# A change to a kernel

A Trainium2 kernel in Tile. Each change is traced through the code before it is run; then its result is given, and at the end why.

## The inputs

From the reference program:

~~~python
kernel_name = 'mk_adj_resnorm_d2_adj_64_948a06'
~~~

The reference program's inputs, by name, type and shape:

~~~text
x: float32 [128, 128, 64]
adj: float32 [128, 128, 128]
L0_gnn_W1: float32 [128, 192]
L0_gnn_b1: float32 [192]
L0_gnn_W2: float32 [192, 64]
L0_gnn_b2: float32 [64]
L1_gnn_W1: float32 [64, 64]
L1_gnn_b1: float32 [64]
L1_gnn_W2: float32 [64, 64]
L1_gnn_b2: float32 [64]
L1_gnn_W_ih: float32 [192, 64]
L1_gnn_b_ih: float32 [192]
L1_gnn_W_hh: float32 [192, 64]
L1_gnn_b_hh: float32 [192]
~~~

## The kernel

This version passes the check below.

~~~python
from contextlib import ExitStack
import concourse.bass as bass
import concourse.tile as tile
from concourse import mybir
from concourse.masks import make_identity, make_upper_triangular
from concourse._compat import with_exitstack
F32 = mybir.dt.float32
BF16 = mybir.dt.bfloat16
I32 = mybir.dt.int32
AF = mybir.ActivationFunctionType
ALU = mybir.AluOpType
AX = mybir.AxisListType
N = 128
F = 64
H = 192
HC = 96
G = 4
K = 64
W0 = 8
W1 = 4
C = 2
CH = 2
BIGR = 2.0 ** 23
EPS = 1e-5
PER = 100000
TIMETABLE = {
    "load": (-268618,), "masks": (-266066,), "ranks": (-232900, -232900), "degrees": (-257102, -254423),
    "turned": (-224742, -220574), "counts": (-234901,), "offsets": (-217678, -211964, -197704, -192380, -189932),
    "owners": (-35894, -35894), "places": (-179586, -177714),
    "pieces": (-221915, -212465, -212465, -212025, -212025, -210034, -207896, -206287, -204509, -201502, -201502),
    "others": (-93885, -63613), "values0": (-168677, -168312, -168312), "pick0": (-187243, -177588, -157318, -147219),
    "pick1": (-101562, -99096), "over0": (-86465, -86465), "over2": (-91716, -89070), "base0": (-71690,),
    "base1": (-115079,), "base2": (-74898,), "base3": (-66289,), "together0": (-90368, -86071, -54801),
    "sums0": (-16639, -16639, -6895), "joined0": (-42043,), "joined2": (-9054,),
    "together1": (-31159, -22707, -22707), "together2": (-54332, -29252, -26680), "sums2": (-10324, -7550, -6743),
    "together3": (-14410, -11697, -11388), "second": (1322, 1729, 6614, 12070, 12714, 14947), "turn": (17589, 19125),
    "message1": (22148, 22871), "message2": (24221, 25357), "message3": (34134, 47496),
    "gates": (52002, 52335, 59212, 59212, 60471, 61641),
    "update": (63484, 134926, 134926, 146356, 147450, 212137, 231447, 236648, 276814),
    "seed0": (-137838, -111380, -107532, -90909, -89996, -88760, -70167, -48540),
    "gather0": (-132826, -123102, -109699, -102053, -101463, -95122, -90696, -82750, -82750, -77811, -77618, -69952,
        -66122, -48012, -38905, -32104), "keep0": (-129922, -97944, -81962, -65602),
    "reduce": (-116740, -102949, -100299, -89511, -89215, -81357, -75312, -71801, -69013, -44762, -33692, -24596),
    "seed1": (-80653, -43141), "gather1": (-77673, -72671, -67801, -55447, -41338, -33923, -28108, -20295),
    "keep1": (-76545, -38998), "reduce1": (-70927, -59829, -52180, -31003, -23063, -16037),
}
SETUP = (-227883, -212853, -185033, -155144, -101231, 22249)
FIRST = {
    "load": (-236749, -176840), "masks": (-192323,), "ranks": (-160512, -153527), "degrees": (-172354, -159518),
    "turned": (-108605, -102394), "counts": (-146837,), "offsets": (-115482, -109556, -106790, -103472, -99536),
    "places": (-98687, -93949),
    "pieces": (-169807, -166786, -164278, -164278, -164278, -164278, -158634, -152826, -143767, -142875, -113691),
    "values0": (-148521, -139633, -130220), "pick0": (-141784, -133982, -133982, -103074), "pick1": (-92485, -74065),
    "over0": (-88306, -87641),
}
@with_exitstack
def adj_resnorm_kernel(
    ctx: ExitStack,
    tc: tile.TileContext,
    x: bass.AP,
    xT: bass.AP,
    adjT: bass.AP,
    w1: bass.AP,
    b1: bass.AP,
    w2: bass.AP,
    b2: bass.AP,
    g_w1: bass.AP,
    g_b1: bass.AP,
    g_w2: bass.AP,
    g_b2: bass.AP,
    w_ihT: bass.AP,
    b_ih: bass.AP,
    w_hhT: bass.AP,
    b_hh: bass.AP,
    out: bass.AP,
):
    nc = tc.nc
    NB = x.shape[1]
    ng = NB // G
    const = ctx.enter_context(tc.tile_pool(name="const", bufs=1))
    ident = const.tile([N, N], F32, name="ident")
    ident_h = const.tile([N, N], BF16, name="ident_h")
    minus = const.tile([N, N], BF16, name="minus")
    upper = const.tile([N, N], F32, name="upper")
    incl = const.tile([N, N], BF16, name="incl")
    incl2 = const.tile([N, N], BF16, name="incl2")
    strict = const.tile([N, N], BF16, name="strict")
    strict_w = const.tile([N, N], BF16, name="strict_w")
    halves = const.tile([N, 2], BF16, name="halves")
    ones_h = const.tile([N, N], BF16, name="ones_h")
    zeros = const.tile([N, 512], BF16, name="zeros")
    nhalf = const.tile([N, G], F32, name="nhalf")
    nseg_all = const.tile([N, NB], BF16, name="nseg_all")
    iota = const.tile([N, N], BF16, name="iota")
    step = const.tile([N, N], BF16, name="step")
    ramp = const.tile([N, W0 + W1, N], BF16, name="ramp")
    wab = const.tile([N, 2, H], F32, name="wab")
    wall = const.tile([N, 2 * H], F32, name="wall")
    w2c = const.tile([N, 2, F], F32, name="w2c")
    b1c = const.tile([N, 2], F32, name="b1c")
    b2bc = const.tile([N, F], F32, name="b2bc")
    NBI = H + 256 + F
    bias = const.tile([N, NBI], F32, name="bias")
    three = const.tile([N, NBI], BF16, name="three")
    bi = const.tile([N, H], F32, name="bi")
    b1r, bias3, gb2 = three[:, 0:H], three[:, H : H + 256], three[:, H + 256 : NBI]
    gw1 = const.tile([N, N], F32, name="gw1")
    gw2 = const.tile([N, N], F32, name="gw2")
    gb1 = const.tile([N, 1], F32, name="gb1")
    wm = const.tile([N, H], F32, name="wm")
    wx = const.tile([N, H], F32, name="wx")
    def each(t, n):
        return t.rearrange("p (o c) -> p o c", o=1).to_broadcast([t.shape[0], n, t.shape[1]])
    def three_rows(cs, piece, at):
        for c in range(3):
            nc.vector.tensor_copy(piece[:, cs], bias[:, cs])
            if c == 0:
                nc.vector.tensor_scalar(three[:, cs], piece[:, cs], at[:, c : c + 1], None, ALU.mult)
            else:
                nc.vector.scalar_tensor_tensor(
                    out=three[:, cs], in0=piece[:, cs], scalar=at[:, c : c + 1], in1=three[:, cs],
                    op0=ALU.mult, op1=ALU.add,
                )
            if c < 2:
                nc.vector.tensor_sub(bias[:, cs], bias[:, cs], piece[:, cs])
    def setup(ps_g, ps_w):
        def spread(t, src):
            nc.sync.dma_start(t, src.rearrange("(o n) -> o n", o=1).to_broadcast(list(t.shape)))
        for h in range(2):
            nc.sync.dma_start(wab[h * F : (h + 1) * F], w1.rearrange("(c f) h -> f c h", c=2))
        yield
        nc.vector.memset(bias, 0.0)
        nc.sync.dma_start(w2c[:, 0, :], w2[0:N])
        for h in range(2):
            nc.sync.dma_start(w2c[h * F : (h + 1) * F, 1, :], w2[N:H])
        spread(bias[0:3, 0:H], b1)
        spread(bias[F : F + 3, 0 : H - N], b1[N:H])
        spread(bias[F : F + 3, H - N : H], b1[0:N])
        nc.sync.dma_start(b1c[:, 0:1], b1[0:N].rearrange("(h o) -> h o", o=1))
        nc.sync.dma_start(b1c[0:F, 1:2], b1[N:H].rearrange("(h o) -> h o", o=1))
        make_identity(nc, ident)
        make_upper_triangular(nc, upper)
        nc.gpsimd.memset(nhalf, -0.5)
        for i in range(W0 + W1):
            nc.gpsimd.memset(ramp[:, i, :], 2.0 * i + 1.0)
        nc.vector.memset(ones_h, 1.0)
        nc.vector.memset(zeros, 0.0)
        nc.vector.memset(halves, 0.0)
        for h in range(2):
            nc.vector.memset(halves[h * K : (h + 1) * K, h : h + 1], 1.0)
        nc.vector.tensor_copy(ident_h, ident)
        nc.vector.tensor_scalar_mul(minus, ident, -1.0)
        nc.vector.tensor_sub(strict, upper, ident)
        nc.vector.scalar_tensor_tensor(out=incl2, in0=strict, scalar=2.0, in1=ident_h, op0=ALU.mult, op1=ALU.add)
        nc.vector.memset(incl2[0:K, K:N], 0.0)
        nc.vector.tensor_scalar_mul(strict_w, strict, -2.0 * W1)
        nc.vector.tensor_copy(incl, upper)
        nc.vector.tensor_copy(step, ident)
        nc.vector.tensor_sub(step[:, 1:N], ident[:, 1:N], ident[:, 0 : N - 1])
        at = const.tile([N, 3], F32, name="at")
        nc.vector.tensor_add(at, ident[:, 0:3], ident[:, F : F + 3])
        nc.vector.memset(gw1, 0.0)
        nc.vector.memset(gw2, 0.0)
        for i in range(3):
            p = ps_g.tile([N, 2, 512], F32, tag="g", name="pv")
            for c in range(2):
                nc.tensor.matmul(p[:, c, :], ones_h, zeros, start=True, stop=True)
        ips = ps_w.tile([N, N], F32, tag="w", name="ips")
        nc.tensor.matmul(ips, ones_h, strict, start=True, stop=True)
        yield
        nc.vector.tensor_add(wall[0:F, 0:H], wab[0:F, 0, :], wab[0:F, 1, :])
        nc.vector.tensor_scalar_mul(wall[0:F, H : 2 * H], wab[0:F, 1, :], -1.0)
        for o, c in ((0, slice(N, H)), (H - N, slice(0, N))):
            k = c.stop - c.start
            nc.vector.tensor_add(wall[F:N, o : o + k], wab[F:N, 0, c], wab[F:N, 1, c])
            nc.vector.tensor_scalar_mul(wall[F:N, H + o : H + o + k], wab[F:N, 1, c], -1.0)
        nc.vector.tensor_copy(iota, ips)
        yield
        piece = const.tile([N, NBI], BF16, name="piece")
        three_rows(slice(0, H), piece, at)
        yield
        for t, src in ((gw1, g_w1), (gw2, g_w2)):
            for h in range(2):
                nc.sync.dma_start(t[h * F : (h + 1) * F, h * F : (h + 1) * F], src)
        spread(bi, b_ih)
        spread(bias[:, H + F : H + 256], b_hh)
        spread(bias[:, H + 256 : NBI], g_b2)
        spread(b2bc, b2)
        for h in range(2):
            hs = slice(h * F, (h + 1) * F)
            nc.sync.dma_start(gb1[hs], g_b1.rearrange("(h o) -> h o", o=1))
            nc.sync.dma_start(wm[hs, 0:F], w_ihT[:, 128:H])
            nc.sync.dma_start(wm[hs, F:H], w_ihT[:, 0:128])
            nc.sync.dma_start(wx[hs, :], w_hhT)
        yield
        nc.vector.tensor_copy(bias[:, H : H + F], bi[:, 128:H])
        nc.vector.tensor_add(bias[:, H + F : 2 * H], bias[:, H + F : 2 * H], bi[:, 0:128])
        nc.vector.tensor_scalar_mul(bias[:, H + 256 : NBI], bias[:, H + 256 : NBI], 0.5)
        three_rows(slice(H, NBI), piece, at)
    def wide(t, n, w=F):
        return t.rearrange("p (g o) -> p g o", o=1).to_broadcast([N, n, w])
    def made(s, key, pool, shape, dtype, **how):
        if key not in s:
            s[key] = pool.tile(shape, dtype, **how)
        return s[key]
    def tail_parts(s, work, ps_w, n, store):
        name = s["name"]
        side = nc.vector if name == str(ng - 1) else nc.gpsimd
        def layernorm(y, tag, into):
            stats = work.tile([N, n, 6], F32, tag="st" + tag, name=f"stats{tag}_{name}")
            mv = work.tile([N, n, 2], F32, tag="mv" + tag, name=f"mv{tag}_{name}")
            for i in range(n):
                nc.vector.bn_stats(stats[:, i, :], y[:, i, :])
            for i in range(n):
                nc.vector.bn_aggr(mv[:, i, :], stats[:, i, :])
            yield
            ve = work.tile([N, n], F32, tag="ve" + tag, name=f"ve{tag}_{name}")
            nc.gpsimd.tensor_scalar(ve, mv[:, :, 1], EPS, None, ALU.add)
            nm = work.tile([N, n], F32, tag="nm" + tag, name=f"nm{tag}_{name}")
            nc.gpsimd.tensor_scalar(nm, mv[:, :, 0], -1.0, None, ALU.mult)
            rs = work.tile([N, n], F32, tag="rs" + tag, name=f"rs{tag}_{name}")
            nc.gpsimd.tensor_tensor(rs, ve, nhalf[:, 0:n], ALU.pow)
            yield
            nc.gpsimd.tensor_tensor(nm, nm, rs, ALU.mult)
            yield
            s[into] = work.tile([N, n, F], F32, tag=into, name=f"{into}_{name}")
            for i in range(n):
                nc.scalar.activation(
                    s[into][:, i, :], y[:, i, :], AF.Identity, bias=nm[:, i : i + 1], scale=rs[:, i : i + 1]
                )
        def filler(n):
            if name == str(ng - 1):
                p = s["spare"]
                for i in range(n):
                    nc.tensor.matmul(p, ones_h, zeros, start=True, stop=True)
        def second():
            ps = [ps_w.tile([N, 2, F], F32, tag="w", name=f"pw{name}") for h in range(2)]
            hm = s["hmT"]
            for i in range(n):
                nc.tensor.matmul(ps[i % 2][:, i // 2, :], hm[:, i // 2, i % 2, :], w2c[:, 0, :], start=i < 2, stop=False)
            yield
            for i in range(n):
                hs = slice(i % 2 * F, (i % 2 + 1) * F)
                nc.tensor.matmul(ps[i % 2][:, i // 2, :], hm[hs, i // 2, 2, :], w2c[hs, 1, :], start=False, stop=i >= 2)
            yield
            y = work.tile([N, n, F], F32, tag="y0", name=f"y0_{name}")
            for h in range(2):
                nc.vector.tensor_add(y[:, h:n:2, :], ps[h], s["t4"][:, h:n:2, :])
            filler(9)
            yield from layernorm(y, "0", "x1")
        def turn():
            p = ps_w.tile([N, 2, N], F32, tag="w", name=f"pt{name}")
            for i in range(2):
                nc.tensor.transpose(p[:, i, :], s["x1"][:, 2 * i : 2 * i + 2, :], ident)
            yield
            filler(2)
            s["x1T"] = work.tile([N, 2, N], F32, tag="x1T", name=f"x1T{name}")
            nc.scalar.copy(s["x1T"], p)
        def message1():
            p = ps_w.tile([N, 2, N], F32, tag="w", name=f"pm{name}")
            nc.tensor.matmul(p, gw1, s["x1T"], start=True, stop=True)
            yield
            filler(2)
            s["m1"] = work.tile([N, 2, N], F32, tag="m1", name=f"m1_{name}")
            nc.scalar.activation(s["m1"], p, AF.Relu, bias=gb1)
        def message2():
            p = ps_w.tile([N, n, F], F32, tag="w", name=f"pn{name}")
            nc.tensor.matmul(p, ones_h, each(gb2, n), start=True, stop=False)
            for i in range(2):
                nc.tensor.matmul(p[:, 2 * i : 2 * i + 2, :], s["m1"][:, i, :], gw2, start=False, stop=i == 1)
            yield
            filler(1)
            s["m2"] = work.tile([N, n, F], F32, tag="m2", name=f"m2_{name}")
            nc.scalar.activation(s["m2"], p, AF.Relu)
        def message3():
            p = ps_w.tile([N, 2, N], F32, tag="w", name=f"pa{name}")
            for i in range(2):
                for h in range(2):
                    nc.tensor.matmul(
                        p[h * F : (h + 1) * F, i, :], s["m2"][:, 2 * i + h, :], s["adjT"][:, 2 * i + h, :],
                        start=True, stop=True,
                    )
            yield
            filler(1)
            s["mT"] = work.tile([N, 2, N], F32, tag="mT", name=f"mT{name}")
            nc.scalar.activation(s["mT"], p, AF.Relu)
        def gates():
            ps = [ps_w.tile([N, 2, 256], F32, tag="w", name=f"pg{name}") for h in range(2)]
            hs = [slice(h * F, (h + 1) * F) for h in range(2)]
            for h in range(2):
                nc.tensor.matmul(ps[h], ones_h[hs[h]], each(bias3[hs[h]], 2), start=True, stop=False)
            for i in range(2):
                for h in range(2):
                    nc.tensor.matmul(ps[h][:, i, F:256], s["x1T"][hs[h], i, :], wx[hs[h]], start=False, stop=False)
                for h in range(2):
                    nc.tensor.matmul(ps[h][:, i, 0:H], s["mT"][hs[h], i, :], wm[hs[h]], start=False, stop=i == 1)
                yield
            s["rz"] = work.tile([N, n, 128], F32, tag="rz", name=f"rz{name}")
            s["n"] = work.tile([N, n, F], F32, tag="n", name=f"n_{name}")
            t = work.tile([N, n, F], F32, tag="rh", name=f"rh{name}")
            for h in range(2):
                gs = slice(h, n, 2)
                nc.scalar.activation(s["rz"][:, gs], ps[h][:, :, F:H], AF.Sigmoid)
                yield
                nc.vector.tensor_mul(t[:, gs], s["rz"][:, gs, 0:F], ps[h][:, :, H:256])
                nc.vector.tensor_add(s["n"][:, gs], ps[h][:, :, 0:F], t[:, gs])
                yield
        def update():
            t = work.tile([N, n, F], F32, tag="tn", name=f"tn{name}")
            nc.scalar.activation(t, s["n"], AF.Tanh)
            yield
            a = work.tile([N, n, F], F32, tag="ua", name=f"ua{name}")
            side.tensor_tensor(a, s["x1"], t, ALU.subtract)
            yield
            b = work.tile([N, n, F], F32, tag="ub", name=f"ub{name}")
            side.tensor_tensor(b, a, s["rz"][:, :, F:128], ALU.mult)
            yield
            c = work.tile([N, n, F], F32, tag="uc", name=f"uc{name}")
            side.tensor_tensor(c, b, t, ALU.add)
            yield
            y = work.tile([N, n, F], F32, tag="y1", name=f"y1_{name}")
            side.tensor_tensor(y, c, s["x1"], ALU.add)
            yield
            yield from layernorm(y, "1", "o")
            store(s["o"])
        parts = {"second": second, "turn": turn, "message1": message1, "message2": message2, "message3": message3}
        parts["gates"] = gates
        parts["update"] = update
        return parts
    with ExitStack() as fast:
        loads = fast.enter_context(tc.tile_pool(name="loads", bufs=4))
        prep = fast.enter_context(tc.tile_pool(name="prep", bufs=2))
        main = fast.enter_context(tc.tile_pool(name="main", bufs=4))
        work = fast.enter_context(tc.tile_pool(name="work", bufs=2))
        ps_g = fast.enter_context(tc.tile_pool(name="ps_g", bufs=3, space=bass.MemoryType.PSUM))
        ps_w = fast.enter_context(tc.tile_pool(name="ps_w", bufs=2, space=bass.MemoryType.PSUM))
        def loading(s):
            def part():
                g = s["g"]
                gs = slice(g * G, (g + 1) * G)
                s["adjT"] = loads.tile([N, G, N], F32, tag="adjT", name=f"adjT{g}")
                nc.sync.dma_start(s["adjT"], adjT[:, gs, :])
                if g == 0:
                    yield
                s["xT"] = loads.tile([N, 2, N], F32, tag="xT", name=f"xT{g}")
                for h in range(2):
                    nc.sync.dma_start(s["xT"][h * F : (h + 1) * F], xT[:, g * G + h : (g + 1) * G : 2, :])
                s["x"] = loads.tile([N, G, F], F32, tag="x", name=f"x{g}")
                nc.sync.dma_start(s["x"], x[:, gs, :])
                yield
            return part
        def prep_parts(s):
            g = s["g"]
            def masks():
                s["maskT"] = prep.tile([N, G, N], BF16, tag="maskT", name=f"maskT{g}", bufs=3)
                nc.gpsimd.tensor_scalar(s["maskT"], s["adjT"], 0.0, None, ALU.is_gt)
                yield
            def ranks():
                p = ps_w.tile([N, G, N], F32, tag="w", name=f"pc{g}")
                nc.tensor.matmul(p, incl2, s["maskT"], start=True, stop=True)
                yield
                s["rankT"] = prep.tile([N, G, N], BF16, tag="rankT", name=f"rankT{g}")
                nc.scalar.copy(s["rankT"], p)
            def degrees():
                p = ps_w.tile([N, G, 2], F32, tag="w", name=f"pd{g}")
                for i in range(G):
                    nc.tensor.matmul(p[:, i, :], s["maskT"][:, i, :], halves, start=True, stop=True)
                yield
                s["deg"] = prep.tile([N, G], F32, tag="deg", name=f"deg{g}", bufs=3)
                nc.vector.tensor_reduce(s["deg"], p, AX.X, ALU.add)
                s["larger"] = prep.tile([N, G], F32, tag="larger", name=f"larger{g}")
                nc.vector.tensor_reduce(s["larger"], p, AX.X, ALU.max)
            def counts():
                up = prep.tile([N, G], F32, tag="up", name=f"up{g}")
                less = (W1 - 1) / (2.0 * W1)
                nc.gpsimd.tensor_scalar(up, s["larger"], 1.0 / W1, less - float(W0) / W1, ALU.mult, ALU.add)
                rnd = prep.tile([N, G], F32, tag="rnd", name=f"rnd{g}")
                nc.gpsimd.tensor_scalar(rnd, up, less, BIGR, ALU.max, ALU.add)
                s["nseg"] = nseg_all[:, g * G : (g + 1) * G]
                nc.gpsimd.tensor_scalar(s["nseg"], rnd, BIGR, None, ALU.subtract)
                tot = prep.tile([N, G], F32, tag="tot", name=f"tot{g}")
                nc.gpsimd.tensor_scalar(tot, s["nseg"], 2.0 * W1, 2.0 * W0, ALU.mult, ALU.add)
                s["npad"] = prep.tile([N, G], F32, tag="npad", name=f"npad{g}")
                nc.gpsimd.tensor_tensor(s["npad"], tot, s["deg"], ALU.subtract)
                yield
            def offsets():
                p = ps_w.tile([N, 2, G], F32, tag="w", name=f"po{g}")
                for c, m in enumerate((strict, incl)):
                    nc.tensor.matmul(p[:, c, :], m, s["nseg"], start=True, stop=True)
                yield
                off = prep.tile([N, G], F32, tag="off", name=f"off{g}")
                nc.scalar.copy(off, p[:, 1, :])
                s["woff"] = prep.tile([N, G], BF16, tag="woff", name=f"woff{g}")
                nc.scalar.mul(s["woff"], p[:, 0, :], 2.0 * W1)
                yield
                s["till"] = prep.tile([N, G, N], BF16, tag="till", name=f"till{g}")
                for i in range(G):
                    nc.gpsimd.tensor_scalar(s["till"][:, i, :], iota, off[:, i : i + 1], None, ALU.is_lt)
                yield
                p = s["po"] = ps_w.tile([N, G, N], F32, tag="w", name=f"pp{g}")
                nc.tensor.matmul(p, step, s["till"], start=True, stop=True)
                yield
                s["own"] = prep.tile([N, G, N], BF16, tag="own", name=f"own{g}")
                nc.scalar.copy(s["own"], s["po"])
                s["own32"] = prep.tile([N, G, N], F32, tag="own32", name=f"own32_{g}")
                nc.scalar.copy(s["own32"], s["po"])
            def others():
                s["t4"] = prep.tile([N, G, F], F32, tag="t4", name=f"t4_{g}", bufs=3)
                nc.gpsimd.tensor_tensor(s["t4"], each(b2bc, G), wide(s["deg"], G), ALU.mult)
                yield
                nc.gpsimd.tensor_tensor(s["t4"], s["t4"], s["x"], ALU.add)
            def turned():
                p = ps_w.tile([N, G, N], BF16, tag="w", name=f"pr{g}")
                for i in range(G):
                    nc.tensor.transpose(p[:, i, :], s["rankT"][:, i, :], ident_h)
                yield
                s["rank"] = prep.tile([N, G, N], BF16, tag="rank", name=f"rank{g}")
                nc.scalar.copy(s["rank"], p)
            def owners():
                p = ps_w.tile([N, G, N], BF16, tag="w", name=f"pq{g}")
                for i in range(G):
                    nc.tensor.transpose(p[:, i, :], s["own"][:, i, :], ident_h)
                yield
                s["ownT"] = prep.tile([N, G, N], F32, tag="ownT", name=f"ownT{g}")
                nc.scalar.copy(s["ownT"], p)
            def places():
                p = ps_w.tile([N, G, N], F32, tag="w", name=f"ps{g}")
                nc.tensor.matmul(
                    p, ones_h, strict_w.rearrange("p (o n) -> p o n", o=1).to_broadcast([N, G, N]), start=True, stop=False
                )
                for i in range(G):
                    nc.tensor.matmul(
                        p[:, i, :], s["woff"][:, i : i + 1].to_broadcast([N, N]), s["own"][:, i, :], start=False, stop=False
                    )
                    nc.tensor.matmul(p[:, i, :], s["rank"][:, i, :], s["own"][:, i, :], start=False, stop=i == G - 1)
                yield
                s["place"] = prep.tile([N, G, N], BF16, tag="place", name=f"place{g}")
                nc.scalar.copy(s["place"], p)
            def equal(name, rows, src, first):
                n = rows.stop - rows.start
                nc.vector.tensor_tensor(
                    s[name][:, rows],
                    s[src].rearrange("p (o g) n -> p o g n", o=1).to_broadcast([N, n, G, N]),
                    ramp[:, first : first + n].rearrange("p (n o) r -> p n o r", o=1).to_broadcast([N, n, G, N]),
                    ALU.is_equal,
                )
            def pick0():
                s["pick0"] = prep.tile([N, W0, G, N], BF16, tag="pick0", name=f"pick0_{g}")
                for a in range(0, W0, 2 * C):
                    equal("pick0", slice(a, a + 2 * C), "rankT", a)
                    yield
                v = s["pick0"].rearrange("p (q h c) g n -> p q h c g n", q=2, h=2)
                for q in range(2):
                    nc.vector.tensor_tensor(v[:, q, 1], v[:, q, 1], v[:, q, 0], ALU.subtract)
                    yield
            def pick1():
                s["pick1"] = prep.tile([N, 2 * W1 - 1, G, N], BF16, tag="pick1", name=f"pick1_{g}")
                equal("pick1", slice(0, W1), "place", W0)
                yield
                p = s["pick1"]
                nc.vector.tensor_tensor(p[:, W1:], p[:, 1:W1], p[:, 0 : W1 - 1], ALU.subtract)
                yield
            def projected(ps, cols):
                for i in range(2):
                    for h in range(2):
                        ks = slice(h * F, (h + 1) * F)
                        nc.tensor.matmul(
                            ps[h][:, i, :], s["xT"][ks, i, :], wall[ks, cols], start=i == 0, stop=False,
                            skip_group_check=True,
                        )
            def values():
                ps = [ps_w.tile([N, 2, H], F32, tag="w", name=f"pu{g}") for h in range(2)]
                projected(ps, slice(0, H))
                for h in range(2):
                    ks = slice(h * F, (h + 1) * F)
                    nc.tensor.matmul(ps[h], ones_h[ks], each(b1r[ks], 2), start=False, stop=True, skip_group_check=True)
                yield
                for h in range(2):
                    u = made(s, "u", prep, [N, G, H], F32, tag="u", name=f"u{g}")
                    nc.scalar.copy(u[:, h::2, :], ps[h])
                    yield
            def pieces():
                p = ps_g.tile([N, 2, 512], F32, tag="g", name="pv")
                ps = [view(p)[:, h] for h in range(2)]
                projected(ps, slice(H, 2 * H))
                yield
                b = [prep.tile([N, G, H], BF16, tag=f"b{c}", name=f"b{c}_{g}") for c in range(3)]
                s["b0"], s["b1"], s["b2"] = b
                for c in range(3):
                    for h in range(2):
                        nc.scalar.copy(b[c][:, h::2, :], ps[h])
                        yield
                    for h in range(2 if c < 2 else 0):
                        nc.tensor.matmul(
                            ps[h], minus, b[c][:, h::2, :], start=False, stop=c == 1, skip_group_check=True
                        )
                        yield
            return {
                "masks": masks, "ranks": ranks, "degrees": degrees, "counts": counts, "offsets": offsets,
                "turned": turned, "owners": owners, "places": places, "pieces": pieces, "others": others,
                "pick0": pick0, "pick1": pick1, "values0": values,
            }
        nu = (W0 // C, W1)
        order = [(i, k) for i in range(G) for k in range(nu[0])], [(q, k) for q in range(G // 2) for k in range(nu[1])]
        def view(p):
            return p[:, :, 0 : C * H].rearrange("p c (b h) -> p c b h", b=C)
        def seeds(s, t):
            def part():
                for i, k in order[t]:
                    if k % (CH, W1)[t]:
                        continue
                    p = s["pv", t, i, k // CH if t == 0 else 0] = ps_g.tile([N, 2, 512], F32, tag="g", name="pv")
                    v = view(p)
                    if t:
                        src = s["us", i].rearrange("p (c b) h -> p c b h", c=1)
                    else:
                        src = s["u"][:, i, :].rearrange("p (c b h) -> p c b h", c=1, b=1)
                    nc.scalar.copy(v, src.to_broadcast(list(v.shape)))
                    yield
            return part
        def over(s, i0):
            def part():
                g = s["g"]
                p = ps_w.tile([N, 2, H], F32, tag="w", name=f"pz{g}")
                for i in range(2):
                    nc.tensor.matmul(
                        p[:, i, :], s["own32"][:, i0 + i, :], s["u"][:, i0 + i, :], start=True, stop=True
                    )
                yield
                us = main.tile([N, 2, H], F32, tag="us", name=f"us{g}")
                s["us", i0 // 2] = us
                nc.scalar.copy(us, p)
            return part
        def gathers(s, t):
            def part():
                for i, k in order[t]:
                    v = view(s["pv", t, i, k // CH if t == 0 else 0])
                    for j in range(C):
                        pick, gr = (s["pick1"][:, k and W1 - 1 + k, 2 * i + j, :], 2 * i + j) if t else (s["pick0"][:, C * k + j, i, :], i)
                        for c in range(3):
                            for h in range(2):
                                ks = slice(h * K, (h + 1) * K)
                                nc.tensor.matmul(
                                    v[:, h, j, :], pick[ks], s[f"b{c}"][ks, gr, :],
                                    start=False, stop=c == 2, skip_group_check=True,
                                )
                    yield
            return part
        def kept(s, t, i):
            if t:
                return s["acc1", i]
            return s["acc0", i // 2][:, i % 2]
        def keeps(s, t):
            def part():
                for i in range((G, G // 2)[t]):
                    if t:
                        s["acc1", i] = main.tile([N, 2, C, H], F32, tag="acc1", name=f"acc1_{s['g']}")
                    else:
                        made(s, ("acc0", i // 2), main, [N, 2, 2, C, H], F32, tag="acc0", name=f"acc0_{s['g']}")
                    nc.scalar.activation(kept(s, t, i), view(s["pv", t, i, 0]), AF.Relu)
                    yield
            return part
        def adds(s, t):
            def part():
                for i, k in order[t]:
                    if k:
                        a = kept(s, t, i)
                        nc.vector.scalar_tensor_tensor(
                            out=a, in0=view(s["pv", t, i, k // CH if t == 0 else 0]), scalar=0.0, in1=a,
                            op0=ALU.max, op1=ALU.add,
                        )
                        yield
            return part
        def base(s, i):
            def part():
                nb = s["nb", i] = main.tile([N, H], F32, tag="nb", name=f"nb{s['g']}")
                nc.scalar.activation(nb, s["u"][:, i, :], AF.Relu, scale=s["npad"][:, i : i + 1])
                yield
            return part
        def together(s, i):
            def part():
                f = kept(s, 0, i)
                nc.gpsimd.tensor_tensor(f[:, 0], f[:, 0], f[:, 1], ALU.add)
                yield
                nc.gpsimd.tensor_tensor(f[:, 0, 0], f[:, 0, 0], f[:, 0, 1], ALU.add)
                yield
                fs = made(s, ("fs", i // 2), main, [N, 2, H], F32, tag="fs", name=f"fs{s['g']}")
                nc.gpsimd.tensor_tensor(fs[:, i % 2], f[:, 0, 0], s["nb", i], ALU.subtract)
                yield
            return part
        def joined(s, q):
            def part():
                f = kept(s, 1, q)
                nc.gpsimd.tensor_tensor(f[:, 0], f[:, 0], f[:, 1], ALU.add)
                yield
            return part
        def sums(s, i0):
            def part():
                g, q = s["g"], i0 // 2
                p = ps_w.tile([N, 3, N], F32, tag="w", name=f"ph{g}")
                fs = s["fs", q].rearrange("p b h -> p (b h)")
                for i, c in ((0, 0), (1, 2), (2, 1)):
                    nc.tensor.matmul(
                        p[:, i, :], fs[:, c * N : (c + 1) * N], ident, start=i == 0, stop=False, is_transpose=True,
                        skip_group_check=True,
                    )
                yield
                a = kept(s, 1, q)
                for i in range(2):
                    nc.tensor.matmul(
                        p[:, i, :], a[:, 0, i, i * F : i * F + N], s["ownT"][:, i0 + i, :], start=False, stop=True,
                        skip_group_check=True,
                    )
                for i in range(2):
                    nc.tensor.matmul(
                        p[i * F : (i + 1) * F, 2, :], a[:, 0, i, (1 - i) * N : (1 - i) * N + F], s["ownT"][:, i0 + i, :],
                        start=False, stop=True, skip_group_check=True,
                    )
                yield
                hmT = made(s, "hmT", main, [N, 2, 3, N], F32, tag="hmT", name=f"hmT{g}", bufs=2)
                nc.scalar.copy(hmT[:, q], p)
            return part
        def spare(s):
            def part():
                s["spare"] = ps_g.tile([N, 2, 512], F32, tag="g", name="spare")[:, 0, :]
                yield
            return part
        states = [{"g": g, "name": str(g)} for g in range(ng)]
        def storer(g):
            return lambda o: nc.sync.dma_start(out[:, g * G : (g + 1) * G, :], o)
        plan = {}
        name, g, run = "setup", -1, setup(ps_g, ps_w)
        for t in SETUP:
            plan.setdefault(t, []).append(run)
        for g in range(ng):
            s = states[g]
            parts = {"load": loading(s), **prep_parts(s), **tail_parts(s, work, ps_w, G, storer(g))}
            for t in range(2):
                parts.update({f"seed{t}": seeds(s, t), f"gather{t}": gathers(s, t), f"keep{t}": keeps(s, t)})
                parts["reduce" if t == 0 else "reduce1"] = adds(s, t)
            if g == ng - 1:
                parts["spare"] = spare(s)
            for i in range(G):
                parts.update({f"base{i}": base(s, i), f"together{i}": together(s, i)})
            for i in (0, 2):
                parts.update({f"over{i}": over(s, i), f"sums{i}": sums(s, i), f"joined{i}": joined(s, i // 2)})
            if g == ng - 1:
                plan.setdefault(g * PER + TIMETABLE["reduce"][-1] + 1, []).append(parts["spare"]())
            for name, times in TIMETABLE.items():
                if g == 0 and name in FIRST:
                    times = FIRST[name] + times[len(FIRST[name]) :]
                run = parts[name]()
                for t in times:
                    plan.setdefault(g * PER + t, []).append(run)
        with tc.manual_schedule():
            for t in sorted(plan):
                for run in plan[t]:
                    next(run, None)
    with ExitStack() as slow:
        one = slow.enter_context(tc.tile_pool(name="one", bufs=1))
        ps_o = slow.enter_context(tc.tile_pool(name="ps_o", bufs=1, space=bass.MemoryType.PSUM))
        ps_t = slow.enter_context(tc.tile_pool(name="ps_t", bufs=2, space=bass.MemoryType.PSUM))
        pt = ps_o.tile([1, NB], F32, name="pt")
        nc.tensor.matmul(pt, ones_h[:, 0:1], nseg_all, start=True, stop=True)
        most = one.tile([1, 1], F32, name="most")
        nc.vector.tensor_reduce(most, pt, AX.X, ALU.max)
        most_i = one.tile([1, 1], I32, name="most_i")
        nc.vector.tensor_copy(most_i, most)
        flag = nc.values_load(most_i, min_val=0, max_val=N * N)
        with tc.If(flag > N):
            with tc.For_i(0, NB, 1) as b:
                bs = bass.ds(b, 1)
                s = {"name": "d", "adjT": one.tile([N, G, N], F32, name="d_adjT")}
                hmT = s["hmT"] = one.tile([N, 2, 3, N], F32, name="d_hmT")
                s["t4"] = one.tile([N, G, F], F32, name="d_t4")
                for t in (s["adjT"], hmT, s["t4"]):
                    nc.vector.memset(t, 0.0)
                nc.sync.dma_start(s["adjT"][:, 0:1], adjT[:, bs, :])
                s["x"] = one.tile([N, 1, F], F32, name="d_x")
                nc.sync.dma_start(s["x"], x[:, bs, :])
                dxT = one.tile([F, 1, N], F32, name="d_xT")
                nc.sync.dma_start(dxT, xT[:, bs, :])
                maskT = one.tile([N, N], BF16, name="d_maskT")
                nc.vector.tensor_scalar(maskT, s["adjT"][:, 0, :], 0.0, None, ALU.is_gt)
                pm = ps_o.tile([N, N], BF16, tag="m", name="d_pm")
                nc.tensor.transpose(pm, maskT, ident_h)
                mask = one.tile([N, N], BF16, name="d_mask")
                nc.vector.tensor_copy(mask, pm)
                deg = one.tile([N, 1], F32, name="d_deg")
                nc.vector.tensor_reduce(deg, mask, AX.X, ALU.add)
                pd = ps_o.tile([N, N], F32, tag="d", name="d_pd")
                nc.tensor.matmul(pd, ones_h, maskT, start=True, stop=True)
                degb = one.tile([N, N], F32, name="d_degb")
                nc.vector.tensor_copy(degb, pd)
                cs = [slice(0, N), slice(0, F)]
                u, nu, v, total = [], [], [], []
                for c in range(2):
                    k = cs[c].stop
                    for what, at in ((u, c * N), (v, H + c * N)):
                        p = ps_o.tile([N, N], F32, tag="d", name="d_p")
                        nc.tensor.matmul(p[cs[c]], wall[0:F, at : at + k], dxT[:, 0, :], start=True, stop=True)
                        t = one.tile([k, N], F32, name=f"d_uv{at}")
                        if at < H:
                            nc.vector.tensor_scalar(t, p[cs[c]], b1c[cs[c], c : c + 1], None, ALU.add)
                        else:
                            nc.vector.tensor_copy(t, p[cs[c]])
                        what.append(t)
                    t = one.tile([k, N], F32, name=f"d_nu{c}")
                    nc.vector.tensor_scalar_mul(t, u[c], -1.0)
                    nu.append(t)
                    total.append(one.tile([k, N], F32, name=f"d_acc{c}"))
                for j in range(N):
                    m = ps_o.tile([N, N], F32, tag="j", name="d_m", bufs=3)
                    nc.tensor.matmul(m, ident_h[:, j : j + 1].to_broadcast([N, N]), mask, start=True, stop=True)
                    for c in range(2):
                        o = one.tile([cs[c].stop, N], F32, tag=f"junk{c}", name="d_junk", bufs=2)
                        nc.vector.scalar_tensor_tensor(
                            out=o, in0=v[c], scalar=nu[c][:, j : j + 1], in1=m[cs[c]],
                            op0=ALU.max, op1=ALU.mult, accum_out=total[c][:, j : j + 1],
                        )
                for c in range(2):
                    t = one.tile([cs[c].stop, N], F32, tag=f"nd{c}", name="d_nd")
                    nc.vector.tensor_mul(t, u[c], degb[cs[c]])
                    nc.vector.tensor_add(t, t, total[c])
                    nc.vector.tensor_copy(hmT[cs[c], 0, 2 * c, :], t)
                nc.vector.scalar_tensor_tensor(
                    out=s["t4"][:, 0, :], in0=b2bc, scalar=deg, in1=s["x"][:, 0, :], op0=ALU.mult, op1=ALU.add
                )
                for part in tail_parts(s, one, ps_t, G, lambda o: nc.sync.dma_start(out[:, bs, :], o[:, 0:1])).values():
                    for _ in part():
                        pass
def kernel(**inputs):
    import numpy as np
    import concourse.bacc as bacc
    from concourse.bass_utils import run_bass_kernel_spmd
    a = {name: np.asarray(v) for name, v in inputs.items()}
    order = np.argsort([bin(i).count("1") % 2 for i in range(N)], kind="stable")
    a["x"] = a["x"][:, order]
    a["adj"] = a["adj"][:, order][:, :, order]
    laid = [
        ("x", a["x"].transpose(1, 0, 2)),
        ("xT", a["x"].transpose(2, 0, 1)),
        ("adjT", a["adj"].transpose(2, 0, 1)),
        ("w1", a["L0_gnn_W1"]),
        ("b1", a["L0_gnn_b1"]),
        ("w2", a["L0_gnn_W2"]),
        ("b2", a["L0_gnn_b2"]),
        ("g_w1", a["L1_gnn_W1"]),
        ("g_b1", a["L1_gnn_b1"]),
        ("g_w2", a["L1_gnn_W2"]),
        ("g_b2", a["L1_gnn_b2"]),
        ("w_ihT", a["L1_gnn_W_ih"].T),
        ("b_ih", a["L1_gnn_b_ih"]),
        ("w_hhT", a["L1_gnn_W_hh"].T),
        ("b_hh", a["L1_gnn_b_hh"]),
    ]
    nc = bacc.Bacc("TRN2", target_bir_lowering=False, num_devices=1)
    arrays, args = {}, []
    for name, v in laid:
        v = np.ascontiguousarray(v)
        arrays[f"in_{name}_dram"] = v
        args.append(
            nc.dram_tensor(f"in_{name}_dram", v.shape, mybir.dt.from_np(v.dtype), kind="ExternalInput").ap()
        )
    nb = a["x"].shape[0]
    args.append(nc.dram_tensor("out_dram", (N, nb, F), F32, kind="ExternalOutput").ap())
    with tile.TileContext(nc) as tc:
        adj_resnorm_kernel(tc, *args)
    r = run_bass_kernel_spmd(nc, [arrays], core_ids=[0])
    return np.ascontiguousarray(r.results[0]["out_dram"].transpose(1, 0, 2)[:, np.argsort(order)])
~~~

## The check

Each version is built for the chip and then run in the instruction-level simulator with its race detector on. The run must end, and the outputs must be finite and agree with the reference within bounds. A version can fail by a data race, a semaphore race, a deadlock, NaN or inf, wrong values, a read of memory that it has not written, or a refusal by the build. The simulator fills memory that was never written with NaN and refuses most reads of bytes that still belong to an earlier tile. Tile gives a tile its slot at its first write; tiles of one tag take their slots in the order in which the code first writes them, while other ready work may be reordered; a deadlock over slots is found when the kernel is built.

## Change 1, to the kernel above

~~~diff
--- before.py
+++ after.py
@@ -24,34 +24,35 @@
 EPS = 1e-5
 PER = 100000
 TIMETABLE = {
-    "load": (-268618,), "masks": (-266066,), "ranks": (-232900, -232900), "degrees": (-257102, -254423),
-    "turned": (-224742, -220574), "counts": (-234901,), "offsets": (-217678, -211964, -197704, -192380, -189932),
-    "owners": (-35894, -35894), "places": (-179586, -177714),
-    "pieces": (-221915, -212465, -212465, -212025, -212025, -210034, -207896, -206287, -204509, -201502, -201502),
-    "others": (-93885, -63613), "values0": (-168677, -168312, -168312), "pick0": (-187243, -177588, -157318, -147219),
-    "pick1": (-101562, -99096), "over0": (-86465, -86465), "over2": (-91716, -89070), "base0": (-71690,),
-    "base1": (-115079,), "base2": (-74898,), "base3": (-66289,), "together0": (-90368, -86071, -54801),
-    "sums0": (-16639, -16639, -6895), "joined0": (-42043,), "joined2": (-9054,),
-    "together1": (-31159, -22707, -22707), "together2": (-54332, -29252, -26680), "sums2": (-10324, -7550, -6743),
-    "together3": (-14410, -11697, -11388), "second": (1322, 1729, 6614, 12070, 12714, 14947), "turn": (17589, 19125),
-    "message1": (22148, 22871), "message2": (24221, 25357), "message3": (34134, 47496),
-    "gates": (52002, 52335, 59212, 59212, 60471, 61641),
-    "update": (63484, 134926, 134926, 146356, 147450, 212137, 231447, 236648, 276814),
-    "seed0": (-137838, -111380, -107532, -90909, -89996, -88760, -70167, -48540),
-    "gather0": (-132826, -123102, -109699, -102053, -101463, -95122, -90696, -82750, -82750, -77811, -77618, -69952,
-        -66122, -48012, -38905, -32104), "keep0": (-129922, -97944, -81962, -65602),
-    "reduce": (-116740, -102949, -100299, -89511, -89215, -81357, -75312, -71801, -69013, -44762, -33692, -24596),
-    "seed1": (-80653, -43141), "gather1": (-77673, -72671, -67801, -55447, -41338, -33923, -28108, -20295),
-    "keep1": (-76545, -38998), "reduce1": (-70927, -59829, -52180, -31003, -23063, -16037),
+    "load": (-314315,), "masks": (-311269,), "ranks": (-281416, -279535), "degrees": (-308187, -306446),
+    "turned": (-216977, -18671), "counts": (-281475,), "offsets": (-278362, -266464, -265598, -235959, -228391),
+    "owners": (-114645, -103252), "places": (-216789, -211240),
+    "pieces": (-273038, -256927, -256090, -255753, -254760, -253942, -253284, -252972, -247923, -246753, -246417),
+    "others": (-48642, -38879), "values0": (-204357, -202299, -202101), "pick0": (-247137, -218030, -194494, -155013),
+    "pick1": (-206068, -139567), "over0": (-120619, -120619), "over2": (-131924, -127127), "base0": (-101199,),
+    "base1": (-102633,), "base2": (-96559,), "base3": (-101881,), "together0": (-134369, -125773, -76972),
+    "sums0": (-73878, -56171, -50536), "joined0": (-65395,), "joined2": (-53183,),
+    "together1": (-94218, -93539, -86531), "together2": (-94335, -73037, -68500), "sums2": (-55924, -50305, -47321),
+    "together3": (-61616, -60030, -56147), "second": (-42274, -40624, -38722, -25150, -24368, -16967),
+    "turn": (-16540, -16540), "message1": (-10666, -8304), "message2": (-6900, -6900), "message3": (-968, 987),
+    "gates": (8385, 8385, 8385, 9129, 11738, 16452),
+    "update": (29284, 59775, 77080, 90142, 95754, 98858, 188885, 191998, 237400),
+    "seed0": (-180512, -155698, -150193, -133964, -129794, -125285, -102887, -97382),
+    "gather0": (-179308, -160035, -154379, -146286, -146286, -140618, -129197, -117272, -117053, -111617, -111617,
+        -105650, -102042, -100325, -90953, -79402), "keep0": (-169743, -141798, -116680, -101316),
+    "reduce": (-153421, -149190, -144739, -137648, -129147, -115457, -108253, -106534, -104490, -97870, -83890,
+        -79398), "seed1": (-110899, -97109),
+    "gather1": (-110262, -105807, -103429, -100737, -91128, -81296, -75692, -69470), "keep1": (-107690, -84784),
+    "reduce1": (-105273, -102912, -99738, -80132, -70830, -63420),
 }
-SETUP = (-227883, -212853, -185033, -155144, -101231, 22249)
+SETUP = (-333823, -264135, -222944, -213662, -154103, -8690)
 FIRST = {
-    "load": (-236749, -176840), "masks": (-192323,), "ranks": (-160512, -153527), "degrees": (-172354, -159518),
-    "turned": (-108605, -102394), "counts": (-146837,), "offsets": (-115482, -109556, -106790, -103472, -99536),
-    "places": (-98687, -93949),
-    "pieces": (-169807, -166786, -164278, -164278, -164278, -164278, -158634, -152826, -143767, -142875, -113691),
-    "values0": (-148521, -139633, -130220), "pick0": (-141784, -133982, -133982, -103074), "pick1": (-92485, -74065),
-    "over0": (-88306, -87641),
+    "load": (-271395, -221883), "masks": (-232310,), "ranks": (-209286, -196168), "degrees": (-223048, -223048),
+    "turned": (-146650, -97829), "counts": (-190683,), "offsets": (-167728, -154503, -154503, -148847, -143308),
+    "places": (-127603, -127603),
+    "pieces": (-219515, -208038, -199294, -194740, -192183, -189935, -189798, -189169, -188701, -181475, -175675),
+    "values0": (-189241, -187451, -179983), "pick0": (-187474, -178440, -165813, -152460),
+    "pick1": (-116502, -108854), "over0": (-113117, -111941),
 }
 @with_exitstack
 def adj_resnorm_kernel(
@@ -388,14 +389,11 @@
                 for c, m in enumerate((strict, incl)):
                     nc.tensor.matmul(p[:, c, :], m, s["nseg"], start=True, stop=True)
                 yield
-                off = prep.tile([N, G], F32, tag="off", name=f"off{g}")
-                nc.scalar.copy(off, p[:, 1, :])
                 s["woff"] = prep.tile([N, G], BF16, tag="woff", name=f"woff{g}")
                 nc.scalar.mul(s["woff"], p[:, 0, :], 2.0 * W1)
                 yield
                 s["till"] = prep.tile([N, G, N], BF16, tag="till", name=f"till{g}")
-                for i in range(G):
-                    nc.gpsimd.tensor_scalar(s["till"][:, i, :], iota, off[:, i : i + 1], None, ALU.is_lt)
+                nc.vector.tensor_tensor(s["till"], each(iota, G), wide(p[:, 1, :], G, N), ALU.is_lt)
                 yield
                 p = s["po"] = ps_w.tile([N, G, N], F32, tag="w", name=f"pp{g}")
                 nc.tensor.matmul(p, step, s["till"], start=True, stop=True)
@@ -410,19 +408,15 @@
                 yield
                 nc.gpsimd.tensor_tensor(s["t4"], s["t4"], s["x"], ALU.add)
             def turned():
-                p = ps_w.tile([N, G, N], BF16, tag="w", name=f"pr{g}")
-                for i in range(G):
-                    nc.tensor.transpose(p[:, i, :], s["rankT"][:, i, :], ident_h)
-                yield
                 s["rank"] = prep.tile([N, G, N], BF16, tag="rank", name=f"rank{g}")
-                nc.scalar.copy(s["rank"], p)
+                nc.sync.dma_start_transpose(s["rank"], s["rankT"].rearrange("p g n -> p (g n)"))
+                yield
             def owners():
-                p = ps_w.tile([N, G, N], BF16, tag="w", name=f"pq{g}")
-                for i in range(G):
-                    nc.tensor.transpose(p[:, i, :], s["own"][:, i, :], ident_h)
+                t = prep.tile([N, G, N], BF16, tag="ownTh", name=f"ownTh{g}", bufs=1)
+                nc.sync.dma_start_transpose(t, s["own"].rearrange("p g n -> p (g n)"))
                 yield
                 s["ownT"] = prep.tile([N, G, N], F32, tag="ownT", name=f"ownT{g}")
-                nc.scalar.copy(s["ownT"], p)
+                nc.scalar.copy(s["ownT"], t)
             def places():
                 p = ps_w.tile([N, G, N], F32, tag="w", name=f"ps{g}")
                 nc.tensor.matmul(
~~~

### Trace

1. Hunks in order.
- TIMETABLE, SETUP and FIRST get new call times. This changes the order in which every generator step is emitted, and so the lifetimes in tag "w" (2 slots), tag "g" (3 slots of two banks) and the SBUF tags.
- `offsets`: `off` and its copy go; four GpSimd compares become one `nc.vector.tensor_tensor` that reads `p[:, 1, :]` in PSUM, so that "w" tile lives one step longer.
- `turned`: PE transposes, a "w" tile and a scalar copy become one `dma_start_transpose` into `rank`.
- `owners`: likewise, through a new tag `ownTh` (bufs=1, bf16, 1 KiB per partition), then a scalar copy into fp32 `ownT`.

2. Is each generator called often enough? `turned` has its whole body before its one `yield`, so its first call does all and the second is empty. `owners` does its DMA in call 1 and the copy in call 2. `gates` needs six calls and gets 8385, 8385, 8385, 9129, 11738, 16452. `pieces` needs eleven and has eleven in both tables. `offsets` needs five and has five.

3. Tag "w" in steady state, times modulo 100000, first write to last read:
- gates 8385–16452 (two tiles); ranks 18584–20465; offsets' first tile 21638–34402.
- sums0 26122–49464; sums2 44076–52679; second 57726–61278 (two); pp 64041–71609.
- over2 68076–72873; over0 79381; places 83211–88760; turn 83460; message1 89334–91696.
- degrees 91813–93554; message2 93100; values 95643–97899 (two); message3 99032–987.

Never more than two are live. The extended offsets tile overlaps sums0 only, and sums2 starts after 34402. Taking the slots in strict turn also works: each third tile starts after the first one's last read.

4. "w" in the start-up. `ips` lives from -264135 to -222944, and degrees of group 0 at -223048 is the second tile. Group 0 ranks (-209286 to -196168) overlaps group 1 degrees (-208187 to -206446). Group 0 values holds two from -189241, frees one at -187451 and the other at -179983; group 1 ranks comes at -181416, so two are live. Group 1 offsets (-178362 to -165598) overlaps group 0 offsets (-167728 to -154503). Group 1 pp ends at -128391, before group 0 places at -127603 joins over2 (-131924 to -127127). Group 1 places (-116789) meets over0 (-113117) only. No slot cycle.

5. Tag "g". A seed for `(i,0)` is freed by reduce k=1, one for `(i,2)` by k=3. At -180512 the previous group's s7 (to -179398) and q1 (to -163420) plus s0 make three. The next group's pieces at -173038 makes q1, s0, pieces. s1 at -155698 has s0 and pieces beside it; s2 at -150193 follows s0's release at -153421. s3, s4, s5 fill three by -125285; q0 at -110899 follows s3's release at -115457. s6 at -102887 follows s5's at -104490; q1 at -97109 follows s6's at -97870. Three throughout. `spare` is called at -79397, but its first write is the filler at -38722, with no later group competing.

6. Do keeps and reduces still read between the accumulating gathers? For i=0: gather -179308, keep -169743, gather -160035, reduce -153421. In the second tile: gather -154379, reduce -149190, gather -146286, reduce -144739. The tight middle trip is i=1, k=2: gather -129197, reduce -129147, next gather -117272. Last: gather -90953, reduce -83890, gather -79402, reduce -79398. For t=1: -110262, keep -107690, -105807, reduce -105273, -103429, -102912, -100737, -99738. The q1 run is ordered likewise.

7. Group 0 looks suspicious: its first gather, at -179308, reads `b2`, yet `pieces` ends at -175675. Is that an unwritten read? The gather uses `s[f"b{c}"][ks, gr, :]` with gr=0. Call 10, at -181475, copies `b[c][:, h::2, :]` with h=0, which is graphs 0 and 2. Graph 1 is first gathered at -146286, so the bytes needed are present. Seed 0 at -180512 reads `u[:, 0]`, written at -187451. Picks 2 and 3 are differenced at -165813, before -160035; picks 6 and 7 at -152460 (-155013 in other groups), before -146286.

8. Other producer orders.
- Group 0: rankT -196168, turned -146650, own -143308, places -127603, pick1 -116502. Later groups: rankT -279535, turned -216977, places -216789.
- owners -114645 and -103252 precede the sums use at -56171. over0's copy (-111941 in group 0) precedes seed1 -110899.
- together1 ends -86531 and together0 -76972, before sums0 -73878; together3 -56147 before sums2 -55924.
- hmT is complete at -47321, before second -42274; t4 at -38879, before its add at -38722; turn's two calls precede message1.
- Setup: `wall` and `iota` at -222944 precede pieces -219515; `b1r` at -213662 precedes values -189241; `gb2` at -8690 precedes message2 -6900.

9. SBUF lifetimes against bufs × 100000. `b0`, first written -256927 and last read -69470, spans 187457, under 200000. `pick0` spans 167735; `deg` about 258000 with three slots; `adjT` about 313000 with four; `x1` about 113000 with two. `ownTh` spans 11393 with one. All waits point back in emission order, including those on the sync queue, where transposes now stand among loads and stores.

10. Is the new compare legal? `each(iota, G)` is bf16 SBUF [128,4,128]; `wide(p[:, 1, :], G, N)` is fp32 PSUM with a step-0 last dim; the output is bf16 SBUF. The Trainium skill's PSUM page allows a VectorE instruction one PSUM tensor input, and there is one. Scalar `woff` and this op read one bank from two engines; Tile serializes a same-bank pair within a tensor. `p` is rebound to pp only after the read. The values compared are the integers that `off` held.

11. The DMA transpose: the input is [128, 512] bf16, the output [128,4,128]. The DMA page requires an HWDGE issuer, an SBUF destination, 2-byte elements and partitions in sixteens, and all hold. Row g*128+n of the transposed input lands at partition n, block g, if the builder lays 128-row blocks along the middle dim, which is the layout that `s["rank"][:, i, :]` needs. The builder's handling is not printed. All transposes issue from sync, so there is a single transposing stream, and the corruption between two streams does not arise. Tile orders readers after the DMA completes. `ident_h` keeps its slow-path use.

12. Weighing: no slot, order or legality fault was found. The riskiest new access is the transposed write of `rank` and `ownTh`; `nc.sync.dma_start_transpose(s["rank"], s["rankT"].rearrange("p g n -> p (g n)"))` closes it with matching shapes, leaving only the block layout as residual risk. The forecast is a pass; wrong values or a build refusal at the transpose would come next.

Verdict before the run: it passes the check (chance of passing: 83 in 100).

### Result

The version passed the check. It also gave the right result on a Trainium2 chip.

## Why change 1 passed

A near version deadlocked:

~~~text
DeadlockException: Deadlock detected!
Tile adjT4_985 (needed by I-986, InstDMACopy from kernel.py::337) is waiting for a slot of tag 'adjT' of pool 'loads' (bufs=4); all of that tag's slots are held by adjT0_116, adjT1_107, adjT2_318, adjT3_456.
Tile pw0_913 (needed by I-915, InstMatmult from kernel.py::235) is waiting for a slot of tag 'w' of pool 'ps_w' (bufs=2); all of that tag's slots are held by po2_877, pw0_912.
If the tiles on a line above must be live at the same time, raise bufs= for their tag or give some of them another tag.
  line 755, in kernel: with tile.TileContext(nc) as tc:
~~~

From that version to this one:

~~~diff
--- before.py
+++ after.py
@@ -23,29 +23,35 @@
 BIGR = 2.0 ** 23
 EPS = 1e-5
-PER = 10000
+PER = 100000
 TIMETABLE = {
-    "load": (-19000,), "masks": (-7000,), "ranks": (-2500, -2500), "degrees": (-5000, -4800), "turned": (-1200, -1000),
-    "counts": (-3000,), "offsets": (-800, -700, 500, 600, 700), "owners": (13600, 13800),
-    "places": (4500, 4800), "pieces": (2200, 2300, 2301, 2302, 2303, 2304, 2305, 2306, 2307, 2308, 2309), "others": (14000, 15000),
-    "values0": (-900, -850, -800),
-    "pick0": (-500, 2500, 4600, 5000), "pick1": (5000, 6300),
-    "over0": (7500, 7800), "over2": (12000, 12300),
-    "base0": (8000,), "base1": (8100,), "base2": (8200,), "base3": (8300,),
-    "together0": (14000, 14100, 14200), "sums0": (18100, 18150, 18200), "joined0": (15500,), "joined2": (19500,),
-    "together1": (15500, 15700, 15900), "together2": (17400, 17500, 17600), "sums2": (19600, 19700, 19800),
-    "together3": (19100, 19200, 19300),
-    "second": (20000, 20500, 20600, 20700, 20800, 20900), "turn": (21000, 21050), "message1": (21100, 21150),
-    "message2": (21200, 21250), "message3": (21300, 22000), "gates": (26000, 26200, 26400, 26600, 26700, 26800),
-    "update": (28000, 28100, 29000, 30000, 33000, 38000, 44000, 48000, 60000),
-    "seed0": (8400, 9400, 10900, 11900, 13400, 14400, 15900, 16900), "gather0": (8500, 9000, 9500, 10000, 11000, 11500, 12000, 12500, 13500, 14000, 14500, 15000, 16000, 16500, 17000, 17500), "keep0": (8750, 11250, 13750, 16250), "reduce": (9250, 9750, 10250, 11750, 12250, 12750, 14250, 14750, 15250, 16750, 17250, 17750),
-    "seed1": (12200, 17200), "gather1": (12300, 12700, 13100, 13500, 17300, 17700, 18100, 18500), "keep1": (12500, 17500), "reduce1": (12900, 13300, 13700, 17900, 18300, 18700),
+    "load": (-314315,), "masks": (-311269,), "ranks": (-281416, -279535), "degrees": (-308187, -306446),
+    "turned": (-216977, -18671), "counts": (-281475,), "offsets": (-278362, -266464, -265598, -235959, -228391),
+    "owners": (-114645, -103252), "places": (-216789, -211240),
+    "pieces": (-273038, -256927, -256090, -255753, -254760, -253942, -253284, -252972, -247923, -246753, -246417),
+    "others": (-48642, -38879), "values0": (-204357, -202299, -202101), "pick0": (-247137, -218030, -194494, -155013),
+    "pick1": (-206068, -139567), "over0": (-120619, -120619), "over2": (-131924, -127127), "base0": (-101199,),
+    "base1": (-102633,), "base2": (-96559,), "base3": (-101881,), "together0": (-134369, -125773, -76972),
+    "sums0": (-73878, -56171, -50536), "joined0": (-65395,), "joined2": (-53183,),
+    "together1": (-94218, -93539, -86531), "together2": (-94335, -73037, -68500), "sums2": (-55924, -50305, -47321),
+    "together3": (-61616, -60030, -56147), "second": (-42274, -40624, -38722, -25150, -24368, -16967),
+    "turn": (-16540, -16540), "message1": (-10666, -8304), "message2": (-6900, -6900), "message3": (-968, 987),
+    "gates": (8385, 8385, 8385, 9129, 11738, 16452),
+    "update": (29284, 59775, 77080, 90142, 95754, 98858, 188885, 191998, 237400),
+    "seed0": (-180512, -155698, -150193, -133964, -129794, -125285, -102887, -97382),
+    "gather0": (-179308, -160035, -154379, -146286, -146286, -140618, -129197, -117272, -117053, -111617, -111617,
+        -105650, -102042, -100325, -90953, -79402), "keep0": (-169743, -141798, -116680, -101316),
+    "reduce": (-153421, -149190, -144739, -137648, -129147, -115457, -108253, -106534, -104490, -97870, -83890,
+        -79398), "seed1": (-110899, -97109),
+    "gather1": (-110262, -105807, -103429, -100737, -91128, -81296, -75692, -69470), "keep1": (-107690, -84784),
+    "reduce1": (-105273, -102912, -99738, -80132, -70830, -63420),
 }
-SETUP = (-8001, -7999, -7610, -7370, -700, -690)
+SETUP = (-333823, -264135, -222944, -213662, -154103, -8690)
 FIRST = {
-    "load": (-8000, -7998), "masks": (-7580,), "ranks": (-7520, -7515), "degrees": (-7389, -7388), "counts": (-7387,),
-    "offsets": (-7372, -7371, -7370, -7369, -7369), "turned": (-7359, -7358),
-    "values0": (-7368, -7367, -7367), "pieces": (-7366, -7365, -7364, -7364, -7363, -7363, -7363, -7363, -7363, -7363, -7363),
-    "places": (-7357, -7356), "pick0": (-7512, -7365, -7364, -7364),
-    "pick1": (-7352, -7352), "over0": (-7349, -7348),
+    "load": (-271395, -221883), "masks": (-232310,), "ranks": (-209286, -196168), "degrees": (-223048, -223048),
+    "turned": (-146650, -97829), "counts": (-190683,), "offsets": (-167728, -154503, -154503, -148847, -143308),
+    "places": (-127603, -127603),
+    "pieces": (-219515, -208038, -199294, -194740, -192183, -189935, -189798, -189169, -188701, -181475, -175675),
+    "values0": (-189241, -187451, -179983), "pick0": (-187474, -178440, -165813, -152460),
+    "pick1": (-116502, -108854), "over0": (-113117, -111941),
 }
 @with_exitstack
~~~

The easiest break was the longer life of offsets' first "w" tile. `nc.vector.tensor_tensor(s["till"], each(iota, G), wide(p[:, 1, :], G, N), ALU.is_lt)` reads PSUM on call 3, so `po` stays held until then. `second` needs both "w" slots at once.

In this version `"offsets": (-278362, -266464, -265598,` puts `po` at 21638 to 34402 modulo 100000. `second` takes its pair at 57726, after sums0 (49464) and sums2 (52679).

The near version, with `PER = 10000`, has `po2` from 19200 to 20500, while group 0's `second` starts at 20000: three tiles for two slots. The message names exactly these holders, `po2_877` and `pw0_912`, with `pw0_913` waiting. The likely cycle: PE stops at `pw0_913`; group 1's gather, also at 20000, stands behind it; the Vector reduce at 20250 waits for that gather; the compare that frees `po2` stands behind the reduce at 20500.

The `adjT4` line fits too: its load at 21000 precedes `adjT0`'s read in message3 at 21300. Here it loads at 85685, after -968. Whether that wait alone would deadlock was not run.

The deciding rule comes from the message and the code: under a fixed emission order, a slot's release must not stand behind the instruction that waits for it.

The trace in hindsight. The forecast was right. Step 3 decided it: counting "w" tiles with the extended offsets life, where the near version fails.

Step 5, "Three throughout", is false: at -133964 only s3 is live, since pieces ended at -146417, s1 at -144739 and s2 at -137648. The true bound is at most three, so its conclusion stands.

Step 11 rested on builder handling that is not printed, the 128-row block layout; the result, on simulator and chip, settles that doubt for `rank` and `ownTh`. The intervals of steps 3, 4, 6 and 9 recount correctly.

To carry over. When a hand-timed schedule moves a PSUM tile's last read to a later step, recount the live tiles of that tag at every first write across overlapping groups, and check that each release does not stand behind the waiter through another engine's queue.
